# A change to a kernel

A Trainium2 kernel in raw Bass. Each change is traced through the code before it is run; then its result is given, and at the end why.

## The inputs

From the reference program:

~~~python
kernel_name = 'mk_macaron_d1_jaxref_r8_ad4abf'
_drawn_inputs = setup_inputs
def setup_inputs(seed: int=0):
    np.random.seed(seed)
    _w = jnp.asarray
    def _L0_attn_setup():
        import jax, jax.numpy as jnp
        import numpy as np
        B, N, D = (4, 512, 128)
        EPS = 1e-05
        key = jax.random.key(seed)
        kx, kq, kk, kv, ka, kg, ko = jax.random.split(key, 7)
        s = D ** (-0.5)
        return {'x': jax.random.normal(kx, (B, N, D), dtype=jnp.float32), 'gamma': jnp.ones((D,), dtype=jnp.float32), 'wq': jax.random.normal(kq, (D, D), dtype=jnp.float32) * s, 'wk': jax.random.normal(kk, (D, D), dtype=jnp.float32) * s, 'wv': jax.random.normal(kv, (D, D), dtype=jnp.float32) * s, 'wa': jax.random.normal(ka, (D, 2 * D), dtype=jnp.float32) * s, 'wg': jax.random.normal(kg, (D, D), dtype=jnp.float32) * s, 'wo': jax.random.normal(ko, (D, D), dtype=jnp.float32) * s}
    _L0_attn_in = _L0_attn_setup()
    def _L0_ffn_setup():
        import jax, jax.numpy as jnp
        import numpy as np
        B, S, D, E, H = (2, 128, 128, 16, 256)
        TOP_K = 2
        TEMP = 1.0
        key = jax.random.key(seed)
        ks = jax.random.split(key, 4)
        sc_d = 1.0 / np.sqrt(D)
        sc_h = 1.0 / np.sqrt(H)
        return {'x': jax.random.normal(ks[0], (B, S, D), dtype=jnp.float32), 'Wr': jax.random.normal(ks[1], (D, E), dtype=jnp.float32) * sc_d, 'br': jnp.zeros((E,), dtype=jnp.float32), 'W1': jax.random.normal(ks[2], (E, D, H), dtype=jnp.float32) * sc_d, 'b1': jnp.zeros((E, H), dtype=jnp.float32), 'W2': jax.random.normal(ks[3], (E, H, D), dtype=jnp.float32) * sc_h, 'b2': jnp.zeros((E, D), dtype=jnp.float32)}
    _L0_ffn_in = _L0_ffn_setup()
    _d = {'L0_attn_x': _L0_attn_in['x'], 'L0_attn_gamma': _L0_attn_in['gamma'], 'L0_attn_wq': _L0_attn_in['wq'], 'L0_attn_wk': _L0_attn_in['wk'], 'L0_attn_wv': _L0_attn_in['wv'], 'L0_attn_wa': _L0_attn_in['wa'], 'L0_attn_wg': _L0_attn_in['wg'], 'L0_attn_wo': _L0_attn_in['wo'], 'L0_ffn_Wr': _L0_ffn_in['Wr'], 'L0_ffn_br': _L0_ffn_in['br'], 'L0_ffn_W1': _L0_ffn_in['W1'], 'L0_ffn_b1': _L0_ffn_in['b1'], 'L0_ffn_W2': _L0_ffn_in['W2'], 'L0_ffn_b2': _L0_ffn_in['b2']}
    _x0 = _d['L0_attn_x']
    _d['L0_attn_x'] = jax.random.normal(jax.random.fold_in(jax.random.key(seed), 1), (32, 256, 128), dtype=_x0.dtype)
    del _x0
    return _d
def setup_inputs(seed=0):
    import zlib
    import numpy as np
    out = dict(_drawn_inputs(seed))
    spreads = {'L0_attn_gamma': (1.0, 0.2),
     'L0_ffn_br': (0.0, 0.1),
     'L0_ffn_b1': (0.0, 0.1),
     'L0_ffn_b2': (0.0, 0.1)}
    factors = {}
    for name, (base, spread) in spreads.items():
        noise = np.random.default_rng([zlib.crc32(name.encode()), seed]).standard_normal(out[name].shape)
        drawn = base * np.exp(spread * noise) if base else spread * noise
        out[name] = jnp.asarray(drawn.astype(out[name].dtype))
    for name, factor in factors.items():
        out[name] = (out[name] * factor).astype(out[name].dtype)
    return out
~~~

## The kernel

This version passes the check below. Parts that the changes do not touch are left out, as marked.

~~~python
import concourse.bass as bass
from concourse import mybir
from contextlib import ExitStack
P = 128
D = 128
B, N = 32, 256
E, H = 16, 256
G = 4
T = B * N // G // P
C = N // T
BG = B // G
NT = 2 * T + E
NP = NT // 2
SLOTS = 4
XBUF = 3
EPS = 1e-5
TINY = 1e-18
ORDER = [("N", (0, 0), None), ("R", 0, 0), ("K", 0, 0, 0), ("W", 0, 0), ("N", (0, 1), None), ("R", 0, 1), ("K", 0, 1, 0),
         ("W", 0, 1), ("N", (0, 2), None), ("N", (0, 3), None), ("E", 0, 0, 0, 0, 24), ("R", 0, 2), ("G", 0, 0, 0, 4),
         ("K", 0, 2, 0), ("W", 0, 2), ("R", 0, 3), ("E", 0, 1, 0, 0, 12), ("C", 0, 0, 0, 4), ("S", 0), ("N", None, 0),
         ("T", 0), ("A0", 0), ("K", 0, 3, 0), ("A", 0), ("I", 0), ("W", 0, 3), ("A1", 0), ("G", 0, 1, 0, 4),
         ("E", 0, 1, 0, 12, 24), ("E", 0, 2, 0, 0, 12), ("A2", 0), ("A3", 0), ("C", 0, 1, 0, 4), ("S", 1),
         ("E", 0, 2, 0, 12, 24), ("N", (1, 0), 1), ("R", 1, 0), ("T", 1), ("A0", 1), ("G", 0, 2, 0, 4), ("K", 1, 0, 0),
         ("A", 1), ("C", 0, 2, 0, 3), ("I", 1), ("W", 1, 0), ("A1", 1), ("E", 0, 3, 0, 0, 24),
         ("A2", 1), ("C", 0, 2, 3, 4), ("S", 2), ("A3", 1), ("G", 0, 3, 0, 2),
         ("E", 1, 0, 0, 0, 4), ("N", (1, 1), 2), ("R", 1, 1), ("T", 2), ("A0", 2), ("G", 0, 3, 2, 4), ("K", 1, 1, 0),
         ("A", 2), ("C", 0, 3, 0, 4), ("I", 2), ("W", 1, 1), ("A1", 2), ("E", 1, 0, 0, 4, 24), ("E", 1, 1, 0, 0, 4),
         ("A2", 2), ("S", 3), ("A3", 2), ("G", 1, 0, 0, 2),
         ("E", 1, 1, 0, 4, 8), ("N", (1, 2), 3), ("R", 1, 2), ("T", 3), ("A0", 3), ("G", 1, 0, 2, 4), ("K", 1, 2, 0),
         ("A", 3), ("C", 1, 0, 0, 4), ("I", 3), ("W", 1, 2), ("A1", 3), ("E", 1, 1, 0, 8, 24), ("E", 1, 2, 0, 0, 8),
         ("A2", 3), ("A3", 3),
         ("E", 1, 2, 0, 8, 12), ("N", (1, 3), None), ("R", 1, 3), ("G", 1, 1, 0, 4), ("K", 1, 3, 0), ("K", 1, 3, 1), ("W", 1, 3),
         ("C", 1, 1, 0, 4), ("E", 1, 2, 0, 12, 24), ("E", 1, 3, 0, 0, 20), ("G", 1, 2, 0, 4),
         ("C", 1, 2, 0, 4), ("E", 1, 3, 1, 0, 12), ("G", 1, 3, 0, 3), ("C", 1, 3, 0, 3), ("G", 1, 3, 3, 4),
         ("C", 1, 3, 3, 4)]
HALVED = ((1, 3),)
SLOT = {(f, g, 0): g for f in range(2) for g in range(G)}
SLOT.update({(f, g, 1): (g + 1) % G for f, g in HALVED})
TILES = {(f, g, h): (T * 3 // 4, T // 4)[h] if (f, g) in HALVED else T for f, g, h in SLOT}
def build(nc, x, gamma, wq, wk, wv, wa, wg, wo, wr, br, w1, b1, w2, b2, out):
    f32, bf16, i32, u32 = mybir.dt.float32, mybir.dt.bfloat16, mybir.dt.int32, mybir.dt.uint32
    ALU = mybir.AluOpType
    ACT = mybir.ActivationFunctionType
    AX = mybir.AxisListType
    ds = bass.ds
    add, sub, mult = ALU.add, ALU.subtract, ALU.mult
    x_v = x.rearrange("(g b) (c l) d -> g (b c) l d", g=G, l=T)
    out_v = out.rearrange("(g b) (c l) d -> g (b c) l d", g=G, l=T)
    rows_in = [nc.dram_tensor(f"rows_in{i}", (NT * P, D), f32, kind="Internal").ap() for i in range(G)]
    rows_out = [nc.dram_tensor(f"rows_out{i}", (NT * P, D), f32, kind="Internal").ap() for i in range(G)]
    up_weights = nc.dram_tensor("up_weights", (E, D, H + 2), f32, kind="Internal").ap()
    bias2_parts = nc.dram_tensor("bias2_parts", (3, E, D), bf16, kind="Internal").ap()
    kind_no = {}
    psum_before = {}
    pairs_by = {}
    pairs_at = {}
    ranks_by = {}
    gathers = []
    seen, last, pairs = {}, None, 0
    for st in ORDER:
        if st[0] == "E":
            pairs_at[st] = pairs
            pairs += st[5] - st[4]
            pairs_by[st[1:4]] = pairs
        if st[0] == "G" and st[1:3] not in gathers:
            gathers.append(st[1:3])
        ranks_by[st] = seen.get("K", 0)
        kind_no[st] = seen.get(st[0], 0)
        seen[st[0]] = kind_no[st] + 1
        psum_before[st] = last
        if st[0] in ("R", "T", "A", "E", "A3"):
            last = st
    def rows_put(f, g, half):
        if half == 1:
            return XBUF + HALVED.index((f, g)), 16 * 2 * TILES[f, g, 1]
        rn = kind_no[("R", f, g)]
        return rn % XBUF, 16 * 2 * sum(TILES[st[1], st[2], 0] for st in kind_no if st[0] == "R"
                                       and kind_no[st] <= rn and kind_no[st] % XBUF == rn % XBUF)
    with ExitStack() as ctx:
        def sb(name, shape, dt):
            return ctx.enter_context(nc.sbuf_tensor(name, shape, dt))
        def sem(name):
            return ctx.enter_context(nc.semaphore(name))
        X = sb("X", [P, G, T, D], f32)
        XL = sb("XL", [P, XBUF, T, D], f32)
        WUP = sb("WUP", [P, SLOTS, 2, H + 2], f32)
        W2 = sb("W2", [P, E * H], f32)
        B2R = sb("B2R", [3, E * D], bf16)
        WA = sb("WA", [P, 6, D], f32)
        WO = sb("WO", [P, D], f32)
        WR = sb("WR", [P, E], f32)
        BR = sb("BR", [P, E], f32)
        GM = sb("GM", [P, 1], f32)
        GS = sb("GS", [P, 1], f32)
        ident = sb("ident", [P, P], f32)
        onesf = sb("onesf", [P, P], f32)
        before = sb("before", [P, P], bf16)
        ones = sb("ones", [P, P], bf16)
        iota_i = sb("iota_i", [P, NT], i32)
        iota_f = sb("iota_f", [P, NT], f32)
        keep = sb("keep", [P, E, T + 1], f32)
        IDX = sb("IDX", [P, G, T, 2], u32)
        WGT = sb("WGT", [P, G, 2, T], f32)
# ... lines 104 to 113 left out
        XT = sb("XT", [P, T * D], f32)
        LG = sb("LG", [P, T, E], f32)
        MX = sb("MX", [P, T, 8], f32)
        IX = sb("IX", [P, T, 8], u32)
        IXF = sb("IXF", [P, T, 2], f32)
# ... lines 119 to 134 left out
        eo = sb("eo", [P, 2, 4, D], f32)
        got = sb("got", [P, T, 2, D], f32)
        kv = sb("kv", [P, T * P], f32)
        cr = sb("cr", [P, T, P], f32)
        ci = sb("ci", [P, T, P], f32)
        qg = sb("qg", [P, T * P], f32)
        S = sb("S", [P, 4 * T * P], f32)
        scratch = sb("scratch", [P, 512 + NT * E], f32)
        W = T * P
        tmp = [S[:, i * W:(i + 1) * W] for i in range(4)]
        XN = kv[:].rearrange("p (l d) -> p l d", l=T)
        def spans(buf, rows, count):
            return buf.rearrange("p (f j c) -> p f j c", f=rows, j=count)
        span2, span4 = spans(S[:, 0:2 * W], 4, T // 2), spans(S[:, 2 * W:3 * W], 4, T // 4)
        span8, span16 = spans(scratch[:, 0:1024], 4, T // 8), spans(XT[:, 0:4 * P], 4, 1)
        before2 = spans(S[:, 3 * W:4 * W], 2, T // 2)
        Y = XT[:, 0:4 * P].rearrange("p (f b c) -> p f b c", f=4, b=BG)
        zeros = kv[:]
        b2f = S[0:E, 0:D]
        b2p = S[0:E, 1024:2048].bitcast(bf16)[:, 0:3 * D].rearrange("e (k h) -> e k h", k=3)
        hot = scratch[:, 0:512].rearrange("p (k t e) -> p k t e", k=2, t=T)
        sel = scratch[:, 512:1024].rearrange("p (k t e) -> p k t e", k=2, t=T)
        tcmp = scratch[0:1, 512:512 + NT * E].rearrange("p (t e) -> p t e", t=NT)
        ps = [ctx.enter_context(nc.psum_tensor(f"bank{i}", [P, 512], f32)) for i in range(8)]
        x_in = [sem(f"x_in{g}") for g in range(G)]
        zeroed = [sem(f"zeroed{i}") for i in range(G)]
        w_in, down_in, up_put = sem("w_in"), sem("down_in"), sem("up_put")
        bias_in, parts_out, bias_rows = sem("bias_in"), sem("parts_out"), sem("bias_rows")
        consts, zero_ready, parts_ready = sem("consts"), sem("zero_ready"), sem("parts_ready")
        dve_chain, pool_chain = sem("dve_chain"), sem("pool_chain")
        rank_read, x_added, gs_ready = sem("rank_read"), sem("x_added"), sem("gs_ready")
        xl_ready, xt_ps, xt_sb, logits_ps = sem("xl_ready"), sem("xt_ps"), sem("xt_sb"), sem("logits_ps")
        gap_ready, gap_exp, mask_ready, rank_ps, rows_ready = (sem("gap_ready"), sem("gap_exp"), sem("mask_ready"),
                                                             sem("rank_ps"), sem("rows_ready"))
        experts_ready = sem("experts_ready")
        scattered = [sem(f"scattered{i}") for i in range(XBUF + len(HALVED))]
        logits_read = sem("logits_read")
        norm_ready, xn_ready_act = sem("norm_ready"), sem("xn_ready_act")
        qg_ready = sem("qg_ready")
        xs_in = [sem(f"xs_in{i}") for i in range(2)]
        eo_out = [sem(f"eo_out{i}") for i in range(2)]
        up_in = [sem(f"up_in{i}") for i in range(SLOTS)]
        xsT_ps, xsT_sb, hid_ps, hid_sb = sem("xsT_ps"), sem("xsT_sb"), sem("hid_ps"), sem("hid_sb")
        eo_ps, eo_sb = sem("eo_ps"), sem("eo_sb")
        got_in = [sem(f"got_in{i}") for i in range(4)]
        combined = sem("combined")
        xn_ready, xnT_ps, xnT_sb = sem("xn_ready"), sem("xnT_ps"), sem("xnT_sb")
        proj_ps, proj_act, proj_dve = sem("proj_ps"), sem("proj_act"), sem("proj_dve")
        r2_ready, r_ready, log_ready, inv_ready = sem("r2_ready"), sem("r_ready"), sem("log_ready"), sem("inv_ready")
        m_ready = sem("m_ready")
        y_ready, wo_ps, stored = sem("y_ready"), sem("wo_ps"), sem("stored")
        block = ctx.enter_context(nc.Block())
        small_weights, down_weights, up_parts = 9 * 16, 2 * 16, 3 * 16
        @block.sync
        def _(sp):
            sp.dma_start(X[:, 0, :, :], x_v[0]).then_inc(x_in[0], 16)
            sp.dma_start(b2f, b2).then_inc(bias_in, 16)
            sp.dma_start(WR[:], wr).then_inc(w_in, 16)
            sp.dma_start(BR[:], br.partition_broadcast(P)).then_inc(w_in, 16)
            sp.dma_start(GM[:], gamma.rearrange("(d o) -> d o", o=1)).then_inc(w_in, 16)
            for i, w in enumerate((wq, wg, wk, wv)):
                sp.dma_start(WA[:, i, :], w).then_inc(w_in, 16)
            sp.dma_start(WA[:, 4:6, :], wa.rearrange("d (a c) -> d a c", a=2)).then_inc(w_in, 16)
            sp.dma_start(WO[:], wo).then_inc(w_in, 16)
            sp.dma_start(up_weights[:, :, 0:H], w1).then_inc(up_put, 16)
            for c in range(2):
                sp.dma_start(up_weights[:, :, H + c:H + c + 1],
                             b1[:, c * P:(c + 1) * P].rearrange("e (p o) -> e p o", o=1),
# ... lines 203 to 205 left out
            for g in range(G):
                for i in range(NT // T):
                    sp.dma_start(rows_in[g][i * P * T:(i + 1) * P * T, :].rearrange("(p t) d -> p (t d)", p=P),
                                 zeros).then_inc(zeroed[g], 16)
                if g == 0:
# ... lines 211 to 218 left out
                    sp.dma_start(X[:, g + 2, :, :], x_v[g + 2]).then_inc(x_in[g + 2], 16)
            sp.wait_ge(up_put, up_parts)
            def experts(at, f, g, half, lo, hi):
                slot = SLOT[f, g, half]
                def load_rows(d, old=True):
                    if old:
                        sp.wait_ge(xsT_ps, at - 2 + d * 2)
                def load_weights(d, v, old=True):
                    words = sp.value_load(TE4[0:1, slot, ds(d + lo // 2, 1)], min_val=0, max_val=E ** 4 - 1)
                    for h in range(2):
                        u = 2 * v + h
                        if old:
                            sp.wait_ge(hid_sb, at + (h - 3) + d * 2)
                        for a in range(2):
                            e = (words // E ** (2 * h + a)) % E if 2 * h + a < 3 else words // E ** 3
                            sp.dma_start(WUP[:, u, a, :],
                                         up_weights[ds(e, 1), :, :].rearrange("o d h -> (o d) h")).then_inc(up_in[u], 16)
                def rows(d, v):
                    sp.dma_start(xs[:, v, :, :],
                                 rows_in[slot][ds((d + lo // 2) * 4 * P, 4 * P), :].rearrange("(q p) d -> p q d", p=P)).then_inc(xs_in[v], 16)
                sp.wait_ge(experts_ready, kind_no[("K", f, g, half)] + 1)
                load_weights(0, 0, at > 0)
                which, count = rows_put(f, g, half)
                sp.wait_ge(scattered[which], count)
                for d in range(2):
                    load_rows(d, at > 0)
                    rows(d, d)
                load_weights(1, 1, at > 0)
                if hi - lo > SLOTS:
                    with sp.Fori(1, (hi - lo) // SLOTS) as q:
                        for v in range(2):
                            load_rows(q * 2 + v)
                            rows(q * 2 + v, v)
                            load_weights(q * 2 + v, v)
            waiting = []
            for st in ORDER:
                if st[0] == "E":
                    experts(pairs_at[st], *st[1:])
                    for cn, g in waiting:
                        sp.wait_ge(combined, 4 * (cn + 1))
                        sp.dma_start(out_v[g], X[:, g, :, :]).then_inc(stored, 16)
                    waiting = []
                if st[0] == "C" and st[1] == 1 and st[4] == 4:
                    waiting.append((gathers.index(st[1:3]), st[2]))
            for cn, g in waiting:
                for i in range(4):
                    sp.wait_ge(combined, 4 * cn + i + 1)
                    quarter = slice(i * T // 4, (i + 1) * T // 4)
                    sp.dma_start(out_v[g][:, quarter, :], X[:, g, quarter, :]).then_inc(stored, 16)
            sp.wait_ge(stored, 16 * (G + 3 * len(waiting)))
            for u in range(2):
                sp.wait_ge(eo_out[u], 16 * (pairs // SLOTS))
        @block.gpsimd
        def _(pool):
            chain = [0]
            def link(ins):
                chain[0] += 1
                ins.then_inc(pool_chain, 1)
                pool.wait_ge(pool_chain, chain[0])
            pool.memset(zeros, 0.0).then_inc(zero_ready, 1)
            pool.memset(ones[:], 1.0)
            link(pool.memset(onesf[:], 1.0))
            pool.affine_select(out=ident[:], in_=onesf[:], compare_op=ALU.is_equal, fill=0.0, base=0,
                               pattern=[[-1, P]], channel_multiplier=1)
            pool.affine_select(out=before[:], in_=onesf[:], compare_op=ALU.is_gt, fill=0.0, base=0,
                               pattern=[[1, P]], channel_multiplier=-1)
            link(pool.iota(iota_i[:], [[1, NT]], base=0, channel_multiplier=0))
            link(pool.memset(keep[:], 1.0))
            pool.memset(keep[:, :, 0:1], 0.0)
            pool.tensor_copy(iota_f[:], iota_i[:]).then_inc(consts, 1)
            def scatter(n, f, g, half):
                slot, tiles = SLOT[f, g, half], TILES[f, g, half]
                b, (which, _) = kind_no[("R", f, g)] % XBUF, rows_put(f, g, half)
                pool.wait_ge(rows_ready, n + 1)
                pool.wait_ge(zeroed[slot], 16 * (NT // T))
                for j in range(T - tiles if half else 0, T if half else tiles):
                    for k in range(2):
                        pool.indirect_dma_start(rows_in[slot], bass.IndirectOffsetOnAxis(IDX[:, g, j, k:k + 1], 0),
                                                XL[:, b, j, :], None).then_inc(scattered[which], 16)
            def gather(n, f, g, lo, hi):
                half = lo * T // 4 // TILES[f, g, 0]
                rows = (2 * TILES[f, g, half] + E) * P
                for u in range(2):
                    pool.wait_ge(eo_out[u], 16 * (pairs_by[f, g, half] // SLOTS))
                if n > 0:
                    pool.wait_ge(combined, n * 4)
                for j in range(lo * T // 4, hi * T // 4):
                    for k in range(2):
                        pool.indirect_dma_start(got[:, j, k, :], None, rows_out[SLOT[f, g, half]][0:rows, :],
                                                bass.IndirectOffsetOnAxis(IDX[:, g, j, k:k + 1], 0)).then_inc(got_in[j // 4], 16)
            def normalize(n, g):
                pool.wait_ge(norm_ready, n + 1)
                for j in range(T // 2):
                    ins = pool.tensor_scalar(XN[:, j, :], X[:, g, j, :], rs[:, T + j:T + j + 1], nb[:, T + j:T + j + 1],
                                             mult, add)
                    if j % 4 == 3:
                        ins.then_inc(xn_ready, 1)
            def gate(n):
                pool.wait_ge(proj_act, 20 * (n + 1))
                pool.tensor_tensor(qg[:], qg[:], tmp[3], mult).then_inc(qg_ready, 1)
            for st in ORDER:
                if st[0] == "N" and st[1] is not None and st[2] is not None:
                    normalize(kind_no[st], st[2])
                if st[0] == "A1":
                    gate(kind_no[st])
                if st[0] == "K":
                    scatter(kind_no[st], *st[1:])
                if st[0] == "G":
                    gather(gathers.index(st[1:3]), *st[1:])
        @block.scalar
        def _(act):
            def normalize(normed, g):
                act.wait_ge(norm_ready, normed)
                for j in range(T // 2, T):
                    ins = act.activation(XN[:, j, :], X[:, g, j, :], ACT.Identity,
                                         scale=rs[:, T + j:T + j + 1], bias=nb[:, T + j:T + j + 1])
                    if j % 4 == 3:
                        ins.then_inc(xn_ready_act, 1)
            def route(n):
                for i in range(4):
                    act.wait_ge(xt_ps, 4 * n + i + 1)
                    act.activation(XT[:, i * 512:(i + 1) * 512], ps[i][:], ACT.Copy).then_inc(xt_sb, 1)
            def weigh(n):
                act.wait_ge(gap_ready, n + 1)
                act.activation(gexp[:], gap[:], ACT.Exp).then_inc(gap_exp, 1)
            def experts(at, f, g, half, lo, hi):
                pairs = hi - lo
                def gelu(m, v, u):
                    act.wait_ge(hid_ps, at + m + 1)
                    for k in range(4):
                        ins = act.activation(hidT[:, v, k * P:(k + 1) * P], ps[2 + v][:, k * P:(k + 1) * P], ACT.Gelu,
                                             bias=WUP[:, u, k // 2, H + k % 2:H + k % 2 + 1])
                    ins.then_inc(hid_sb, 1)
                def move_eo(m, u, q=None):
                    act.wait_ge(eo_ps, at + m + 1)
                    if q is not None and u % 2 == 0:
                        act.wait_ge(eo_out[u // 2], 16 * (at // SLOTS + q))
                    act.activation(eo[:, u // 2, u % 2 * 2:u % 2 * 2 + 2, :].rearrange("p a b -> p (a b)"),
                                   ps[6 + u % 2][:, 0:256], ACT.Copy).then_inc(eo_sb, 1)
                def store(m, u):
                    act.wait_ge(eo_sb, at + m + 2)
                    act.dma_start(rows_out[SLOT[f, g, half]][ds((m + lo) * 2 * P, 4 * P), :].rearrange("(q p) d -> p q d", p=P),
                                  eo[:, u // 2, :, :]).then_inc(eo_out[u // 2], 16)
                def move_xsT(m, v):
                    act.wait_ge(xsT_ps, at + m + 1)
                    act.activation(xsT[:, v, :], ps[v][:, 0:256], ACT.Copy).then_inc(xsT_sb, 1)
                def step(m, u, q, static):
                    if not static or m < pairs:
                        gelu(m, u % 2, u)
                    if u % 2 == 1 and (not static or m >= 3):
                        store(m - 3, (u - 3) % SLOTS)
                    if not static or m + 2 < pairs:
                        move_xsT(m + 2, u % 2)
                    if not static or m >= 1:
                        late = q + (u - 1) // SLOTS
                        move_eo(m - 1, (u - 1) % SLOTS, late if not static or late + at > 0 else None)
                move_xsT(0, 0)
                move_xsT(1, 1)
                first = min(pairs, SLOTS if at else 2 * SLOTS)
                for m in range(first):
                    step(m, m % SLOTS, m // SLOTS, True)
# ... lines 380 to 386 left out
            def turn(n, routed):
                act.wait_ge(logits_ps, routed)
                for i in range(4):
                    act.wait_ge(xnT_ps, 4 * n + i + 1)
                    act.activation(XT[:, i * 512:(i + 1) * 512], ps[i][:], ACT.Copy, scale=GS[:, 0:1]).then_inc(xnT_sb, 1)
            def product(n, k):
                act.wait_ge(proj_ps, 24 * n + k + 1)
                return ps[(6 + k) % 8][:]
            def attention(n):
                for blk in range(4):
# ... lines 397 to 407 left out
            def invert(n):
                act.wait_ge(r_ready, n + 1)
                act.activation(tmp[0], tmp[2], ACT.Ln).then_inc(log_ready, 1)
                act.wait_ge(log_ready, n + 1)
                act.activation(tmp[0], tmp[0], ACT.Exp, scale=-1.0).then_inc(inv_ready, 1)
            def gate(n):
                act.activation(tmp[1], tmp[2], ACT.Sigmoid).then_inc(m_ready, 1)
                for blk in range(4):
                    cols = slice(blk * 512, (blk + 1) * 512)
                    act.activation(qg[:, cols], product(n, 16 + 2 * blk), ACT.Copy).then_inc(proj_act, 1)
                    ins = act.activation(tmp[3][:, cols], product(n, 17 + 2 * blk), ACT.Silu)
                    ins.then_inc(proj_act, 1)
# ... lines 420 to 443 left out
        def _(pe):
            def free_banks(st):
                old = psum_before[st]
                if old is None:
                    return
                done = kind_no[old] + 1
                if st[0] == "R":
                    if ranks_by[st] > 0:
# ... lines 452 to 454 left out
                if old[0] == "A":
                    pe.wait_ge(proj_act, 20 * done)
                    pe.wait_ge(proj_dve, 4 * done)
                if old[0] == "A3" and st[0] != "E":
                    pe.wait_ge(x_added, 4 * done)
            def route(st, n):
                free_banks(st)
# ... lines 462 to 465 left out
                for i in range(5):
                    if i < 4:
                        pe.wait_ge(xl_ready, 4 * n + i + 1)
                        for j in range(4 * i, 4 * i + 4):
                            ins = pe.transpose(ps[i][:, j % 4 * P:(j % 4 + 1) * P], XL[:, n % XBUF, j, :], ident[:])
                        ins.then_inc(xt_ps, 1)
                    if i > 0:
# ... lines 473 to 476 left out
            def rank(n):
                pe.wait_ge(mask_ready, n + 1)
                flat = mask[:].rearrange("p t e -> p (t e)")
                pe.matmul(ps[5][:, 0:T * E], before[:], flat, start=True, stop=True)
                pe.matmul(ps[5][:, T * E:2 * T * E], ones[:], flat, start=True, stop=True).then_inc(rank_ps, 1)
            def experts(st, f, g, half, lo, hi):
                at, pairs, slot = pairs_at[st], hi - lo, SLOT[f, g, half]
                free_banks(st)
                pe.wait_ge(experts_ready, kind_no[("K", f, g, half)] + 1)
                if at == 0:
                    pe.wait_ge(bias_rows, 16)
                    pe.wait_ge(down_in, down_weights)
                def turn_x(m, u, q):
                    if u % 2 == 0:
                        pe.wait_ge(xs_in[u // 2], 16 * (at // SLOTS + q + 1))
                    for a in range(2):
                        ins = pe.transpose(ps[u % 2][:, a * P:(a + 1) * P], xs[:, u // 2, u % 2 * 2 + a, :], ident[:])
                    ins.then_inc(xsT_ps, 1)
                def up(m, u, q):
                    pe.wait_ge(up_in[u], 32 * (at // SLOTS + q + 1))
                    pe.wait_ge(xsT_sb, at + m + 1)
                    for a in range(2):
                        for c in range(2):
                            k = 2 * a + c
                            ins = pe.matmul(ps[2 + u % 2][:, k * P:(k + 1) * P], WUP[:, u, a, c * P:(c + 1) * P],
                                            xsT[:, u % 2, a * P:(a + 1) * P], start=True, stop=True)
                    ins.then_inc(hid_ps, 1)
                def experts_of(m):
                    both = pe.value_load(TE2[0:1, slot, ds(m + lo, 1)], min_val=0, max_val=E * E - 1)
                    return both % E, both // E
                def down(m, v, pair, old, static):
                    pe.wait_ge(hid_sb, at + m + 1)
                    if static and m == 0 and psum_before[st][0] == "A3":
                        pe.wait_ge(x_added, 4 * (kind_no[psum_before[st]] + 1))
                    if old:
                        pe.wait_ge(eo_sb, at + m - 1)
                    for a, e in enumerate(pair):
                        o = ps[6 + v][:, a * D:(a + 1) * D]
# ... lines 515 to 519 left out
                def step(m, u, q, static):
                    if not static or m < pairs:
                        up(m, u, q)
                    if not static or m >= 1:
                        pair = experts_of(m - 1)
                    if not static or m + 2 < pairs:
                        turn_x(m + 2, (u + 2) % SLOTS, q + (u + 2) // SLOTS)
                    if not static or m >= 1:
                        down(m - 1, (u - 1) % 2, pair, not static or m >= 3, static)
# ... lines 529 to 538 left out
            def turn(st, n):
                free_banks(st)
                for i in range(4):
                    if i < 2:
                        pe.wait_ge(xn_ready, 2 * n + i + 1)
                    else:
                        pe.wait_ge(xn_ready_act, 2 * n + i - 1)
                    for j in range(4):
                        ins = pe.transpose(ps[i][:, j * P:(j + 1) * P], XN[:, 4 * i + j, :], ident[:])
                    ins.then_inc(xnT_ps, 1)
# ... lines 549 to 568 left out
            def project(st, n, g):
                free_banks(st)
                pe.wait_ge(y_ready, n + 1)
                for i in range(4):
                    for j in range(4):
                        ins = pe.matmul(ps[4 + i][:, j * D:(j + 1) * D], kv[:, (4 * i + j) * P:(4 * i + j + 1) * P], WO[:],
                                        start=True, stop=True)
                    ins.then_inc(wo_ps, 1)
# ... lines 577 to 594 left out
        def _(dve):
            chain = [0]
            def link(ins, times=1):
                chain[0] += times
                ins.then_inc(dve_chain, 1)
                dve.wait_ge(dve_chain, chain[0])
            def measure(g, col):
                for j in range(T):
                    ins = dve.bn_stats(stats[:, col + j, :], X[:, g, j, :])
                link(ins)
            def norm(n, router, ga):
                if router is not None and router[0] == 0:
                    dve.wait_ge(x_in[router[1]], 16)
                if router is not None:
                    measure(router[1], 0)
                c = slice(0 if router else T, T if ga is None else 2 * T)
                dve.tensor_tensor(df[:, c], stats[:, c, 1], stats[:, c, 4], sub)
                dve.tensor_tensor(var[:, c], stats[:, c, 2], stats[:, c, 5], add)
                link(dve.tensor_tensor(m2[:, c], stats[:, c, 1], stats[:, c, 4], add))
                if router is not None:
                    r = slice(0, T)
                    dve.tensor_scalar(var[:, r], var[:, r], 1.0 / D, EPS, mult, add)
                    ins = dve.scalar_tensor_tensor(out=df[:, r], in0=df[:, r], scalar=0.25, in1=df[:, r], op0=mult, op1=mult)
                if ga is not None:
                    a = slice(T, 2 * T)
                    dve.tensor_scalar(var[:, a], var[:, a], (D + EPS) / D, EPS * EPS, mult, add)
                    ins = dve.scalar_tensor_tensor(out=df[:, a], in0=df[:, a], scalar=0.25 * (D + EPS), in1=df[:, a],
                                                   op0=mult, op1=mult)
                link(ins)
                link(dve.tensor_tensor(var[:, c], var[:, c], df[:, c], add))
                dve.tensor_scalar(vh[:, c], var[:, c], -0.5, None, mult)
                link(dve.tensor_scalar(rs[:, c].bitcast(i32), var[:, c].bitcast(i32), -0.5, float(0x5f3759df), mult, add))
                for _ in range(3):
                    link(dve.tensor_tensor(na[:, c], rs[:, c], rs[:, c], mult))
                    link(dve.tensor_tensor(na[:, c], na[:, c], vh[:, c], mult))
                    link(dve.scalar_tensor_tensor(out=rs[:, c], in0=na[:, c], scalar=1.5, in1=rs[:, c], op0=add, op1=mult))
                dve.scalar_tensor_tensor(out=nb[:, c], in0=m2[:, c], scalar=-0.5, in1=rs[:, c],
                                         op0=mult, op1=mult).then_inc(norm_ready, 1)
                dve.wait_ge(norm_ready, n + 1)
                if router is not None:
                    rn = kind_no[("R",) + router]
                    for st in kind_no:
                        if st[0] == "K" and kind_no[("R",) + st[1:3]] == rn - XBUF:
                            which, count = rows_put(*st[1:])
                            dve.wait_ge(scattered[which], count)
                    normalize(router[1], XL[:, rn % XBUF, :, :], 0, T, xl_ready)
                else:
                    for i in range(G):
                        dve.wait_ge(zeroed[i], 16 * (NT // T))
                    normalize(ga, XN, T, T // 2, xn_ready)
            def normalize(g, out, col, tiles, ready):
                for j in range(tiles):
                    ins = dve.tensor_scalar(out[:, j, :], X[:, g, j, :], rs[:, col + j:col + j + 1], nb[:, col + j:col + j + 1],
                                            mult, add)
                    if j % 4 == 3:
                        ins.then_inc(ready, 1)
            def route(n, f, g):
                xl = XL[:, n % XBUF, :, :]
                dve.wait_ge(xl_ready, (T // 4) * (n + 1))
                xg = X[:, g, :, :].rearrange("p t d -> p (t d)")
                dve.scalar_tensor_tensor(out=xg, in0=xl.rearrange("p t d -> p (t d)"), scalar=0.5, in1=xg, op0=mult, op1=add)
                dve.wait_ge(logits_ps, n + 1)
                dve.tensor_tensor(LG[:], ps[4][:, 0:T * E].rearrange("p (t e) -> p t e", t=T),
                                  BR[:].unsqueeze(1).broadcast_to([P, T, E]), add).then_inc(logits_read, 1)
                dve.wait_ge(logits_read, n + 1)
                for j in range(T):
                    ins = dve.max(MX[:, j, :], LG[:, j, :])
                link(ins)
# ... lines 663 to 671 left out
                dve.tensor_tensor(mask[:], hot[:, 0, :, :], hot[:, 1, :, :], add).then_inc(mask_ready, 1)
            def rank(n, f, g, half):
                slot, tiles = SLOT[f, g, half], TILES[f, g, half]
                mine = slice(T - tiles if half else 0, T if half else tiles)
                link(dve.memset(cnt[:] if tiles < T else cnt[:, :, 0:1], 0.0))
                dve.wait_ge(rank_ps, kind_no[("R", f, g)] + 1)
# ... lines 678 to 693 left out
                link(ins)
                for k in range(2):
                    ins = dve.tensor_reduce(rowf[:, :, k:k + 1], sel[:, k, :, :], AX.X, add)
                link(ins)
                dve.tensor_copy(IDX[:, g, mine, :], rowf[:, mine, :]).then_inc(rows_ready, 1)
                link(dve.tensor_tensor(tcmp, iota_f[0:1, :].unsqueeze(2).broadcast_to([1, NT, E]),
                                       cum[0:1, :].unsqueeze(1).broadcast_to([1, NT, E]), ALU.is_ge))
                link(dve.tensor_reduce(tef[:].unsqueeze(2), tcmp, AX.X, add))
                link(dve.tensor_scalar(tef[:], tef[:], float(E - 1), None, ALU.min))
                tef2, tep2 = tef[:].rearrange("o (i a) -> o i a", a=2), tep[:].rearrange("o (i a) -> o i a", a=2)
                link(dve.scalar_tensor_tensor(out=tep[:], in0=tef2[:, :, 1], scalar=float(E), in1=tef2[:, :, 0],
                                              op0=mult, op1=add))
                dve.tensor_copy(TE2[0:1, slot, :], tep[:])
                dve.scalar_tensor_tensor(out=TE4[0:1, slot, :], in0=tep2[:, :, 1], scalar=float(E * E), in1=tep2[:, :, 0],
                                         op0=mult, op1=add).then_inc(experts_ready, 1)
            def weigh(n, g):
                dve.wait_ge(gap_exp, n + 1)
                link(dve.tensor_scalar(den[:], gexp[:], 1.0, None, add))
                link(dve.reciprocal(den[:], den[:]))
                link(dve.tensor_scalar(WGT[:, g, 0, :], den[:], 0.5, None, mult))
                link(dve.tensor_tensor(WGT[:, g, 1, :], WGT[:, g, 0, :], gexp[:], mult))
            def combine(n, g, lo, hi):
                for q in range(lo, hi):
                    dve.wait_ge(got_in[q], 16 * 8 * (n + 1))
                    for k in range(2):
                        for j in range(4 * q, 4 * q + 4):
                            ins = dve.scalar_tensor_tensor(out=X[:, g, j, :], in0=got[:, j, k, :], scalar=WGT[:, g, k, j:j + 1],
                                                           in1=X[:, g, j, :], op0=mult, op1=add)
                        if k == 0:
                            link(ins)
                    ins.then_inc(combined, 1)
                dve.wait_ge(combined, 4 * n + hi)
            def attention(n, g):
                dve.wait_ge(proj_act, 20 * n + 8)
                dve.scalar_tensor_tensor(out=tmp[0], in0=tmp[0], scalar=TINY * TINY, in1=tmp[1],
                                         op0=add, op1=add).then_inc(r2_ready, 1)
                for blk in range(4):
                    cols = slice(blk * 512, (blk + 1) * 512)
                    dve.wait_ge(proj_act, 20 * n + 8 + blk + 1)
                    dve.wait_ge(proj_ps, 24 * n + 8 + 2 * (blk + 1))
                    dve.tensor_tensor(kv[:, cols], ps[(7 + 2 * blk) % 8][:], kv[:, cols], mult).then_inc(proj_dve, 1)
            def gate(n):
                crf, cif = cr[:].rearrange("p l c -> p (l c)"), ci[:].rearrange("p l c -> p (l c)")
                dve.wait_ge(inv_ready, n + 1)
                dve.wait_ge(proj_ps, 24 * (n + 1))
                link(dve.tensor_tensor(XT[:], tmp[2], tmp[0], mult))
                link(dve.scalar_tensor_tensor(out=tmp[0], in0=XT[:], scalar=2.0, in1=tmp[0], op0=sub, op1=mult))
                dve.wait_ge(m_ready, n + 1)
                link(dve.scalar_tensor_tensor(out=tmp[0], in0=tmp[0], scalar=-1.0, in1=tmp[1], op0=mult, op1=mult))
                dve.scalar_tensor_tensor(out=crf, in0=crf, scalar=TINY, in1=tmp[0], op0=add, op1=mult)
                link(dve.tensor_tensor(cif, cif, tmp[0], mult))
            def scan(n):
                k3, q3 = kv[:].rearrange("p (l c) -> p l c", l=T), qg[:].rearrange("p (l c) -> p l c", l=T)
                even, odd = slice(0, T, 2), slice(1, T, 2)
                half = T // 2
                u1, u2 = (XT[:, i * half * P:(i + 1) * half * P].rearrange("p (j c) -> p j c", j=half) for i in range(2))
                for o, x1, x0 in ((span2[:, 2], cr, cr), (u1, ci, ci), (span2[:, 3], cr, ci), (u2, ci, cr),
                                  (span2[:, 0], cr, k3), (span2[:, 1], ci, k3)):
# ... lines 752 to 756 left out
                for low, high, m in ((span2, span4, 4), (span4, span8, 2), (span8, span16, 1)):
# ... lines 758 to 769 left out
                    link(dve.tensor_tensor(high[:, 0:2], high[:, 0:2], low[:, 0:2, 1:2 * m:2, :], add))
                for d, rows in ((1, 4), (2, 4), (4, 4), (8, 2), (4, 2), (2, 2), (1, 2)):
                    first = 2 * d - 1 if rows == 4 or 2 * d == C else 3 * d - 1
                    to, at = slice(first, C, 2 * d), slice(first - d, C - d, 2 * d)
                    m = len(range(first, C, 2 * d))
                    p1, p2 = (XT[:, i:i + rows * BG * m].rearrange("p (f b c) -> p f b c", f=rows, b=BG)
                              for i in (512, 1024))
                    for p, f in ((p1, 2), (p2, 3)):
                        ins = dve.tensor_tensor(p, Y[:, f:f + 1, :, to].broadcast_to([P, rows, BG, m]),
                                                Y[:, 0:rows, :, at], mult)
                    link(ins)
                    link(dve.tensor_tensor(p1[:, 0:2], p1[:, 0:2], Y[:, 0:2, :, to], add))
                    dve.tensor_tensor(Y[:, 0:rows:2, :, to], p1[:, 0:rows:2], p2[:, 1:rows:2], sub)
                    link(dve.tensor_tensor(Y[:, 1:rows:2, :, to], p1[:, 1:rows:2], p2[:, 0:rows:2], add))
                dve.wait_ge(qg_ready, n + 1)
                start = before2[:, :, 0, :].rearrange("p f (b c) -> p f b c", b=BG)
                dve.memset(start[:, :, :, 0:1], 0.0)
                link(dve.tensor_copy(start[:, :, :, 1:C], Y[:, 0:2, :, 0:C - 1]))
                for low, m in ((span8, 1), (span4, 2), (span2, 4)):
                    gap_ = half // m
                    at, to = slice(0, half, gap_), slice(gap_ // 2, half, gap_)
                    p1 = XT[:, 512:512 + 2 * m * P].rearrange("p (f j c) -> p f j c", f=2, j=m)
                    p2 = scratch[:, 0:1024] if m == 4 else XT[:, 1024:1024 + 2 * m * P]
                    p2 = p2.rearrange("p (f j c) -> p f j c", f=2, j=m)
                    for p, f in ((p1, 2), (p2, 3)):
                        ins = dve.tensor_tensor(p, low[:, f:f + 1, 0:2 * m:2, :].broadcast_to([P, 2, m, P]),
                                                before2[:, :, at, :], mult)
                    link(ins)
                    dve.tensor_tensor(before2[:, 0, to, :], p1[:, 0], p2[:, 1], sub)
                    link(dve.tensor_tensor(before2[:, 1, to, :], p1[:, 1], p2[:, 0], add))
                    link(dve.tensor_tensor(before2[:, :, to, :], before2[:, :, to, :], low[:, 0:2, 0:2 * m:2, :], add))
                h, ai_h = span2[:, 0], span2[:, 1]
                dve.tensor_tensor(h, cr[:, even, :], before2[:, 0], mult)
                link(dve.tensor_tensor(ai_h, ci[:, even, :], before2[:, 1], mult))
                link(dve.tensor_tensor(h, h, ai_h, sub))
                link(dve.tensor_tensor(h, h, k3[:, even, :], add))
                dve.tensor_tensor(k3[:, 1:T - 1:2, :], before2[:, 0, 1:half, :], q3[:, 1:T - 1:2, :], mult)
                dve.tensor_tensor(k3[:, T - 1, :], span16[:, 0, 0, :], q3[:, T - 1, :], mult)
                dve.tensor_tensor(k3[:, even, :], h, q3[:, even, :], mult).then_inc(y_ready, 1)
            def add_attention(n, g):
                for i in range(4):
                    dve.wait_ge(wo_ps, 4 * n + i + 1)
                    xq = X[:, g, 4 * i:4 * i + 4, :].rearrange("p t d -> p (t d)")
                    dve.tensor_tensor(xq, ps[4 + i][:], xq, add).then_inc(x_added, 1)
                dve.wait_ge(x_added, 4 * (n + 1))
# ... lines 815 to 821 left out
            for st in ORDER:
# ... lines 823 to 832 left out
                if st[0] == "C":
                    combine(gathers.index(st[1:3]), *st[2:])
                if st[0] == "A":
                    attention(kind_no[st], st[1])
# ... lines 837 to 842 left out
_INS = ["L0_attn_x", "L0_attn_gamma", "L0_attn_wq", "L0_attn_wk", "L0_attn_wv", "L0_attn_wa", "L0_attn_wg", "L0_attn_wo",
        "L0_ffn_Wr", "L0_ffn_br", "L0_ffn_W1", "L0_ffn_b1", "L0_ffn_W2", "L0_ffn_b2"]
def kernel(**inputs):
# ... lines 846 to 850 left out
    for name in _INS:
        a = np.ascontiguousarray(inputs[name])
        arrays["in_" + name] = a
        args.append(nc.dram_tensor("in_" + name, a.shape, mybir.dt.from_np(a.dtype), kind="ExternalInput").ap())
    args.append(nc.dram_tensor("out_0", (B, N, D), mybir.dt.float32, kind="ExternalOutput").ap())
    build(nc, *args)
    return run(nc, [arrays], core_ids=[0]).results[0]["out_0"]
~~~

## The check

Each version is built for the chip and then run in the instruction-level simulator with its race detector on. The run must end, and the outputs must be finite and agree with the reference within bounds. A version can fail by a data race, a semaphore race, a deadlock, NaN or inf, wrong values, a read of memory that it has not written, or a refusal by the build. The simulator fills memory that was never written with NaN and refuses most reads of bytes that still belong to an earlier tile.

## Change 1, to the kernel above

~~~diff
--- before.py
+++ after.py
@@ -13,6 +13,7 @@
 NP = NT // 2
 SLOTS = 4
 XBUF = 3
+IN_FLIGHT = 2
 EPS = 1e-5
 TINY = 1e-18
 ORDER = [("N", (0, 0), None), ("R", 0, 0), ("K", 0, 0, 0), ("W", 0, 0), ("N", (0, 1), None), ("R", 0, 1), ("K", 0, 1, 0),
@@ -286,6 +287,14 @@
             link(pool.memset(keep[:], 1.0))
             pool.memset(keep[:, :, 0:1], 0.0)
             pool.tensor_copy(iota_f[:], iota_i[:]).then_inc(consts, 1)
+            flight, landed = [], {}
+            def launch(to, offsets, of, at, done):
+                if len(flight) >= IN_FLIGHT:
+                    older, value = flight[-IN_FLIGHT]
+                    pool.wait_ge(older, value)
+                pool.indirect_dma_start(to, offsets, of, at).then_inc(done, 16)
+                landed[done] = landed.get(done, 0) + 16
+                flight.append((done, landed[done]))
             def scatter(n, f, g, half):
                 slot, tiles = SLOT[f, g, half], TILES[f, g, half]
                 b, (which, _) = kind_no[("R", f, g)] % XBUF, rows_put(f, g, half)
@@ -293,8 +302,8 @@
                 pool.wait_ge(zeroed[slot], 16 * (NT // T))
                 for j in range(T - tiles if half else 0, T if half else tiles):
                     for k in range(2):
-                        pool.indirect_dma_start(rows_in[slot], bass.IndirectOffsetOnAxis(IDX[:, g, j, k:k + 1], 0),
-                                                XL[:, b, j, :], None).then_inc(scattered[which], 16)
+                        launch(rows_in[slot], bass.IndirectOffsetOnAxis(IDX[:, g, j, k:k + 1], 0),
+                               XL[:, b, j, :], None, scattered[which])
             def gather(n, f, g, lo, hi):
                 half = lo * T // 4 // TILES[f, g, 0]
                 rows = (2 * TILES[f, g, half] + E) * P
@@ -304,8 +313,8 @@
                     pool.wait_ge(combined, n * 4)
                 for j in range(lo * T // 4, hi * T // 4):
                     for k in range(2):
-                        pool.indirect_dma_start(got[:, j, k, :], None, rows_out[SLOT[f, g, half]][0:rows, :],
-                                                bass.IndirectOffsetOnAxis(IDX[:, g, j, k:k + 1], 0)).then_inc(got_in[j // 4], 16)
+                        launch(got[:, j, k, :], None, rows_out[SLOT[f, g, half]][0:rows, :],
+                               bass.IndirectOffsetOnAxis(IDX[:, g, j, k:k + 1], 0), got_in[j // 4])
             def normalize(n, g):
                 pool.wait_ge(norm_ready, n + 1)
                 for j in range(T // 2):
~~~

### Trace

1. The diff, hunk by hunk.
 - Hunk 1 adds `IN_FLIGHT = 2`, a Python constant. It touches no buffer.
 - Hunk 2 adds `flight`, `landed` and `launch` to the gpsimd block. `launch` may emit `pool.wait_ge(older, value)`, then issues the indirect DMA with `.then_inc(done, 16)`.
 - Hunk 3 sends `scatter`'s DMAs through `launch`: source `XL[:, b, j, :]`, destination `rows_in[slot]`, offsets `IDX`, semaphore `scattered[which]`.
 - Hunk 4 sends `gather`'s DMAs through `launch`: destination `got[:, j, k, :]`, source `rows_out[...]`, semaphore `got_in[j // 4]`.

2. Operands. `launch(to, offsets, of, at, done)` passes its four operands on in the old order. For the scatter these are `rows_in[slot]`, the offset object, `XL[:, b, j, :]`, `None`; for the gather `got[...]`, `None`, `rows_out[...]`, the offset object. Both match the removed calls, still issued from gpsimd, which the Trainium skill names as the engine for indirect DMA. No new bytes are read and no tensor is added. This closes.

3. Constants by hand. T = 32 * 256 / 4 / 128 = 16, and NT = 48. A full scatter issues 16 * 2 = 32 DMAs, worth 512 on its semaphore. `rows_put(0, 0, 0)` gives which = 0 and count = 16 * 2 * 16 = 512. The total posted is unchanged, so `sp.wait_ge(scattered[which], count)` and the DVE wait in `norm` keep their meaning.

4. Does the bookkeeping in `landed` agree with the semaphores? Each launch adds 16 to `landed[done]` and 16 to the hardware count, and all increments of `scattered` and `got_in` in the printed code now come from `launch`. For `scattered[0]`, the first K ends at 512, and the next K using buffer 0 continues from there. For `got_in[0]`, a gather of four quarters adds 8 * 16 = 128, which agrees with the DVE's `16 * 8 * (n + 1)`. No value is unreachable.

5. Can the new waits deadlock? Each names a DMA already issued earlier in pool program order. That DMA's own preconditions were waited for before its issue, and it needs nothing later from the pool. With `flight` of length 2 or more, `flight[-2]` is always such an entry. So pool cannot block itself for ever; the waits only slow it. Closed by `flight.append((done, landed[done]))` coming after the issue.

6. First trips of the first scatter, `("K", 0, 0, 0)`, with `scattered[0]` starting at 0.
 - Launch 1 (j = 0, k = 0): `flight` is empty, so no wait. It posts up to 16.
 - Launch 2 (j = 0, k = 1): `len(flight)` is 1, no wait. It posts another 16 on the same semaphore.
 - Launch 3 (j = 1, k = 0): `flight[-2]` is `(scattered[0], 16)`, so `pool.wait_ge(scattered[0], 16)`.
 At that wait launches 1 and 2 are both in flight. Question: must the first 16 come from launch 1?

7. Nothing printed orders launch 2 after the completion of launch 1. Both were issued back to back on the pool, with no wait between. The Trainium skill's DMA page says that DMAs on one queue start in order but need not complete so, and that each of the engines posts its own +1. It gives exactly this case: with two DMAs in flight on one semaphore, a wait for the first one's total can pass on the second one's early completions. So 16 can be reached with launch 2 entirely counted, or with a mixture such as 10 from launch 1 and 6 from launch 2. The wait can be met by different increments.

8. A middle trip. Launch 17 (j = 8, k = 0) waits for launch 15, value 240. Launch 16 may be in flight, and its 16 increments can make up for missing ones of launch 15. The last trip, launch 32 (j = 15, k = 1), waits for launch 30, value 480, while launch 31 is in flight. The pattern holds through the whole scatter.

9. Across the end of a scatter. `("K", 0, 1, 0)` uses which = 1. Its first launch waits for `scattered[0]` >= 496, with launch 32 possibly still in flight, which is ambiguous too. Its second waits for `scattered[0]` >= 512, the full total, and is unambiguous. A change of semaphore therefore clears only one of the waits.

10. Do the earlier waits on these semaphores have the same ambiguity? Before the change, `scattered[which]` is waited for only at full counts of a scatter, and the next scatter on the same buffer follows the DVE's wait on it in `norm`. The two halves of `(1, 3)`, which can be in flight together, have separate semaphores by `XBUF + HALVED.index((f, g))`. `got_in[q]` is waited for at the total of its eight DMAs, and the next gather first waits for `combined`. Those counts need every outstanding increment. The new waits are the first to ask for part of what is outstanding.

11. The gather shows the same. In `("G", 0, 0, 0, 4)`, launch 3 of quarter 0 waits for `got_in[0]` >= 16 with two DMAs on `got_in[0]` outstanding. This would come later than the scatter.

12. Does any data depend on the ambiguous waits? The rows of `XL` are released only by full counts, `got` is read after `got_in[q]` reaches its total, and `rows_in` is read after `scattered` reaches its count. An early pass of a new wait would only let a third DMA start sooner. So neither a data race nor wrong values follows from this; the fault lies in the semaphore use itself.

13. The remaining pool code, `normalize` and `gate`, only starts later. Their waits are on `norm_ready` and `proj_act`, unchanged. The lines left out of scan, experts and attention do not issue on the pool queue's `launch` and do not bear on step 6.

14. Weighing. The operands, totals and progress are sound. The one fault is the partial-count wait with two DMAs of the same semaphore outstanding, met at the third indirect DMA of the first scatter, before any expert runs. The order of completion is not fixed by any wait, so a detector of semaphore races is expected to report it on every schedule. The forecast is a semaphore race on `scattered[0]`.

Verdict before the run: it fails with a semaphore race (chance of passing: 6 in 100).

### Result

The version failed with a semaphore race.

~~~text
SemaphoreRace: Pool (I-3240) waits for semaphore $132 scattered0 >= 16, which can be met by Pool (I-3234) (incremented it to 16) and also by Pool (I-3237) (incremented it to 32): on hardware the wait may pass after either.
~~~

## Trying a fix

Step 7 found it: I-3240 is launch 3's wait for `scattered0` >= 16, and I-3234 and I-3237 are launches 1 and 2. The repair can count every outstanding increment; waiting once per `IN_FLIGHT` launches, for the whole batch, also mends `got_in`.

~~~diff
--- before.py
+++ after.py
@@ -290,7 +290,7 @@
             flight, landed = [], {}
             def launch(to, offsets, of, at, done):
-                if len(flight) >= IN_FLIGHT:
-                    older, value = flight[-IN_FLIGHT]
-                    pool.wait_ge(older, value)
+                if flight and len(flight) % IN_FLIGHT == 0:
+                    for older, value in dict(flight[-IN_FLIGHT:]).items():
+                        pool.wait_ge(older, value)
                 pool.indirect_dma_start(to, offsets, of, at).then_inc(done, 16)
                 landed[done] = landed.get(done, 0) + 16
~~~

Launch 3 now waits for 32, launch 5 for 64, so each wait counts every increment outstanding, and at most two DMAs stay in flight. `dict` keeps the later value of a repeated semaphore. Every call issues an even number of DMAs, so no batch spans two semaphores. Totals and consumers' waits are unchanged, and each new wait names DMAs already issued, so no deadlock should follow. The remaining risk is a fault that the first message hid. Chance of passing: 93 in 100.

The patched version passed the check.

The run confirms that waiting for both DMAs of each pair clears the report; the patched version was not run on a chip. It cures the fault but adds more order than needed: the third DMA now waits for the second as well, so the change's overlap of those two is lost. For the gather, an even number per call is not enough; its pairs stay on one semaphore because each quarter issues eight. No run tested the gather's waits alone.

## Why change 1 failed

The deciding rule is the Trainium skill's DMA page: two DMAs in flight that share a semaphore can fill each other's count. Before the change, `launch` and its waits did not exist, and every wait on these semaphores asked for a full total.

On a chip, only the limit of two would be unreliable: no data rests on the partial waits. So only the checker objects; not run on a chip.

The trace in hindsight. Steps 6 and 7 decided it, and both hold. Recounted: 32 DMAs give 512; launch 17 waits for 240, launch 32 for 480, and the next scatter's first for 496. That scatter's second wait, 512, is the full total. The result settles that the checker rejects a partial-count wait even where no data depends on it. The same fault in the gather, step 11, was not reached; the patched version removes it through the same wait in `launch`. No deciding step rested on a left-out line.

To carry over. When a change adds a wait that limits DMAs in flight, compare the awaited value with everything already issued on that semaphore: if a later DMA on it may be outstanding, and its increments are ordered neither after the wait nor after the increments that the wait counts, the value does not name the older one.
